# A change to a kernel

A Trainium2 kernel in raw Bass. Each change is traced through the code before it is run; then its result is given, and at the end why.

## The inputs

From the reference program:

~~~python
kernel_name = 'mk_xattn_seq_d2_seqx_r8_ae09c7'
~~~

The reference program's inputs, by name, type and shape:

~~~text
x: float32 [32, 56, 128]
ctx_1024: float32 [32, 1500, 128]
mask_BxS_bf0: bool [32, 56]
L0_xattn_sa_wqkv: float32 [128, 384]
L0_xattn_sa_wproj: float32 [128, 128]
L0_xattn_sa_bproj: float32 [128]
L0_xattn_ed_wkv: float32 [128, 256]
L0_xattn_ed_wq: float32 [128, 128]
L0_xattn_ed_wproj: float32 [128, 128]
L0_xattn_ed_bproj: float32 [128]
L0_xattn_ff_w1: float32 [128, 512]
L0_xattn_ff_b1: float32 [512]
L0_xattn_ff_w2: float32 [512, 128]
L0_xattn_ff_b2: float32 [128]
L0_xattn_ln1_g: float32 [128]
L0_xattn_ln1_b: float32 [128]
L0_xattn_ln2_g: float32 [128]
L0_xattn_ln2_b: float32 [128]
L0_xattn_ln3_g: float32 [128]
L0_xattn_ln3_b: float32 [128]
L1_xattn_Wq: float32 [128, 128]
L1_xattn_bq: float32 [128]
L1_xattn_Wk: float32 [128, 128]
L1_xattn_bk: float32 [128]
L1_xattn_Wv: float32 [128, 128]
L1_xattn_bv: float32 [128]
L1_xattn_Wo: float32 [128, 128]
L1_xattn_bo: float32 [128]
L1_xattn_ln_g: float32 [128]
L1_xattn_ln_b: float32 [128]
~~~

## The kernel

This version passes the check below. Parts that the changes do not touch are left out, as marked.

~~~python
from contextlib import ExitStack, contextmanager
import concourse.bass as bass
from concourse import mybir
from concourse.alu_op_type import AluOpType as ALU
F32 = mybir.dt.float32
F32R = mybir.dt.float32r
U8 = mybir.dt.uint8
ACT = mybir.ActivationFunctionType
AX = mybir.AxisListType
B, T, J, C, H = 32, 56, 1500, 128, 16
D = C // H
FF = 4 * C
GH = 4
G = H // GH
HT = H * T
GT = GH * T
NT = 12
JP = J // NT
JB = J // 3
SM = HT // 128
KROWS = 96 + SM
VH = D + 1
VW = 168
TOK = B * T
PT = 2 * T
NP = B // 2
NU = 8
# ... lines 28 to 34 stand in the diff
    with ExitStack() as stack:
        def sb(name, shape, dt=F32):
            return stack.enter_context(nc.sbuf_tensor(name, shape, dt))
        s = {
            "ident": sb("ident", [128, 128]),
            "head_mask": sb("head_mask", [128, H]),
            "quad_mask": sb("quad_mask", [128, GH]),
            "minus_half": sb("minus_half", [128, NT]),
            "zero_cols": sb("zero_cols", [128, 1]),
            "rows": sb("rows", [PT, 6, C]),
            "cols": sb("cols", [C, 9]),
            "bq_scaled": sb("bq_scaled", [C, 1]),
            "kv_bias": sb("kv_bias", [C, 2]),
            "resid": sb("resid", [PT, B // 2, C]),
            "q_hi": sb("q_hi", [C, TOK], F32R),
            "oT_all": sb("oT_all", [128, GH, TOK]),
        }
        s["q_lo"] = s["oT_all"][:, GH - 1, :]
        s["wq1"] = sb("wq1", [C, C])
        for layer in (0, 1):
            s[f"wk{layer}"] = sb(f"wk{layer}", [C, C])
            s[f"wv{layer}"] = sb(f"wv{layer}", [C, C])
            s[f"wo{layer}"] = sb(f"wo{layer}", [C, C])
        ps = stack.enter_context(nc.psum_tensor("ps", [128, 8, 512], F32))
        with ExitStack() as own:
            for name, shape in (("wqkv", [C, 3 * C]), ("wproj", [C, C]), ("wproj_heads", [C, GH, C]), ("w1", [C, FF]), ("w2", [C, 4, C]),
                                ("ed_wkv", [C, 2 * C]), ("b1_cols", [C, 4]), ("causal", [128, T]),
                                ("causal_low", [128, T]), ("wq0", [C, C]), ("x_all", [PT, NP, C])):
                s[name] = own.enter_context(nc.sbuf_tensor(name, shape, F32))
            s["pad"] = own.enter_context(nc.sbuf_tensor("pad", [128, NP, T], U8))
            setup(nc, s, own, ps, x, mask, w)
            with ExitStack() as inner:
                inputs = {name: inner.enter_context(nc.sbuf_tensor(name, shape, F32)) for name, shape in (
                    ("a_qT", [C, TOK]), ("a_kT", [C, B, T]), ("a_v", [T, B, C]), ("a_x_b", [PT, NP, C]))}
                with ExitStack() as own:
                    projections_and_ff(nc, s, own, ps, inputs)
                with ExitStack() as own:
                    self_attention(nc, s, own, ps, inputs)
        for layer in (0, 1):
            with ExitStack() as own:
                cross_attention(nc, s, own, ps, ctx, layer)
            with ExitStack() as own:
                after_cross(nc, s, own, ps, layer, out)
@contextmanager
def semaphores(nc, prefix, names):
    m = {n: nc.alloc_semaphore(prefix + n) for n in names}
    yield m
    nc.clear_and_free_semaphores(list(m.values()))
    nc.all_engine_barrier()
def wait_alone(eng, gates, sem, value):
    eng.wait_ge(sem, value)
    eng.sem_inc(gates, 1)
COLS = ["L0_xattn_ln1_g", "L0_xattn_ln1_b", "L0_xattn_ln2_g", "L0_xattn_ln2_b", "L0_xattn_ln3_g",
        "L0_xattn_ln3_b", "L1_xattn_bq", "L1_xattn_bk", "L1_xattn_bv"]
LN1_G, LN1_B, LN2_G, LN2_B, LN3_G, LN3_B, BQ, BK, BV = range(9)
ROWS = ["L0_xattn_sa_bproj", "L0_xattn_ed_bproj", "L0_xattn_ff_b2", "L1_xattn_bo", "L1_xattn_ln_g",
        "L1_xattn_ln_b"]
SA_B, ED_B, FF_B2, BO, LN_G, LN_B = range(6)
SCALE = [C ** -0.5, D ** -0.5]
def setup(nc, s, own, ps, x, mask, w):
    m = own.enter_context(semaphores(nc, "su_", ["loaded", "pad_zeroed", "mask_loaded", "consts", "consts_dve", "bias_ready", "folded"]))
    loaded, consts, consts_dve = m["loaded"], m["consts"], m["consts_dve"]
    bias_ready, folded = m["bias_ready"], m["folded"]
    loads = [
        (s["x_all"][:, :, :], x.rearrange("b t d -> (b t) d").rearrange("(n p) d -> p n d", p=PT)),
        (s["wqkv"][:, :], w["L0_xattn_sa_wqkv"]),
        (s["wproj"][:, :], w["L0_xattn_sa_wproj"]),
        (s["w1"][:, :], w["L0_xattn_ff_w1"]),
        (s["w2"][:, :, :], w["L0_xattn_ff_w2"].rearrange("(k p) n -> p k n", p=C)),
        (s["ed_wkv"][:, :], w["L0_xattn_ed_wkv"]),
        (s["wq0"][:, :], w["L0_xattn_ed_wq"]),
        (s["wo0"][:, :], w["L0_xattn_ed_wproj"]),
        (s["wq1"][:, :], w["L1_xattn_Wq"]),
        (s["wk1"][:, :], w["L1_xattn_Wk"]),
# ... lines 109 to 369 left out
def self_attention(nc, s, own, ps, inputs):
# ... lines 371 to 374 left out
    scores, negmax, probs = two("scores", [128, H, T]), two("negmax", [128, H]), two("probs", [128, H, T])
# ... lines 376 to 397 left out
    def divide(pool, j, u):
        pool.wait_ge(*m.done("rden_done", j))
        nc.gpsimd.tensor_tensor(probs[u][:, :, :], probs[u][:, :, :],
# ... lines 401 to 421 left out
    def denominators(dve, j, u):
        dve.wait_ge(*m.done("exped", j))
        nc.vector.tensor_reduce(denom[u][:, :], probs[u][:, :, :], AX.X, ALU.add).then_inc(m["denom_done"], 1)
# ... lines 425 to 462 left out
    def exponential(act, j, u):
        act.wait_ge(*m.done("shifted", j))
        nc.scalar.activation(probs[u][:, :, :], scores[u][:, :, :], ACT.Exp).then_inc(m["exped"], 1)
# ... lines 466 to 488 left out
    def score(pe, j, u):
        pe.wait_ge(*m.done("k_blocked", j))
        pe.wait_ge(*m.done("q_staged", j))
        wait_alone(pe, m["pe_gates"], *m.done("masked", j - 1))
        for half in range(2):
            for w in range(2):
                mm = nc.tensor.matmul(ps[64 * w:64 * w + 64, 4 + half, 0:8 * T], q_pair[u][:, w, :],
                                      kblk[u][:, w, 8 * half:8 * half + 8, :].rearrange("p h t -> p (h t)"),
                                      start=True, stop=True)
        mm.then_inc(m["scored"], 1)
    def turn_probabilities(pe, j, u):
        pe.wait_ge(*m.done("divided", j))
        for k in range(TJ):
            wait_alone(pe, m["pe_gates"], *(m.part("p_read", j, k - 1) if k >= 2 else
                                            m.part("p_read", j - 1, k + TJ - 1)))
            for h in range(TH * k, TH * k + TH):
                mm = nc.tensor.transpose(ps[0:T, k % 2, 128 * (h % TH):128 * (h % TH) + 128], probs[u][:, h, :],
# ... lines 506 to 552 left out
    def scalar_step(act, p, u, has):
# ... lines 554 to 559 left out
        if has(1):
            exponential(act, p + 1, 1 - u)
        if has(-2):
            gain(act, p - 2, u)
            high_queries(act, p - 2, u)
        if has(2):
            stage_values(act, p + 2, u)
    def tensor_step(pe, p, u, has):
        if has(0):
            turn_probabilities(pe, p, u)
        if has(-1):
            project_out(pe, p - 1, 1 - u)
        if has(-2):
            transpose_xhat(pe, p - 2, u)
        if has(2):
            score(pe, p + 2, u)
        if has(-2):
            project_queries(pe, p - 2, u)
        if has(0):
            weigh_values(pe, p, u)
    with nc.Block() as block:
        @block.vector
        def _(dve):
            for u in range(2):
                nc.vector.memset(q_pair[u][:, :, :], 0.0).then_inc(m["prepared"], 1)
            nc.vector.scalar_tensor_tensor(out=bias[:, :, :], in0=s["pad"][:, :, :], scalar=MASKED,
                                           in1=s["causal"][:, :].unsqueeze(1).to_broadcast([128, NP, T]),
                                           op0=ALU.mult, op1=ALU.add).then_inc(m["prepared"], 1)
    with nc.Block() as block:
        @block.vector
        def _(dve):
            run_steps(dve, vector_step, -3, (2, NP - 4), NP + 2, NP)
        @block.gpsimd
        def _(pool):
            run_steps(pool, gpsimd_step, -3, (2, NP - 4), NP + 2, NP)
        @block.scalar
        def _(act):
            run_steps(act, scalar_step, -3, (2, NP - 4), NP + 2, NP)
        @block.tensor
        def _(pe):
            run_steps(pe, tensor_step, -3, (2, NP - 4), NP + 2, NP)
def cross_attention(nc, s, own, ps, ctx, layer):
    def sb(name, shape, dt=F32):
        return own.enter_context(nc.sbuf_tensor(f"c{layer}_{name}", shape, dt))
    raw = [sb(f"raw{u}", [JP, NT, C]) for u in range(2)]
    xhat = [sb(f"xhat{u}", [JP, NT, C]) for u in range(2)] if layer == 0 else raw
    stats = [sb(f"stats{u}", [JP, NT, 6]) for u in range(2)]
    mv = sb("mv", [JP, NT, 2])
    ve = sb("ve", [JP, NT])
    rstd = sb("rstd", [JP, NT])
    ctxT = sb("ctxT", [C, J])
    k_hi = sb("k_hi", [C, J], F32R)
    k_lo = sb("k_lo", [C, J], F32R)
    k_op = [sb(f"k_op{u}", [KROWS, G, J], F32R) for u in range(2)]
    v_op = [sb(f"v_op{u}", [JP, NT, VW]) for u in range(2)]
    q_blk = [sb(f"q_blk{u}", [C, H, T], F32R) for u in range(2)]
    q_parts = [sb(f"q_parts{u}", [96, G, T]) for u in range(2)]
    q_op = [sb(f"q_op{u}", [KROWS, G, GH, T], F32R) for u in range(2)]
    part_max = sb("part_max", [128, SM, 3])
    negmax = sb("negmax", [128, SM])
    probs = [sb(f"probs{u}", [JP, HT]) for u in range(NB)]
    wk, wv = s[f"wk{layer}"], s[f"wv{layer}"]
    k_bias = s["kv_bias"][:, 0:1] if layer == 0 else s["cols"][:, BK:BK + 1]
    names = ["loaded0", "loaded1", "stat", "aggr", "ve_done", "rstd_done", "centred", "normed", "transposed", "ctxT_done",
             "k_projected", "k_hi_done", "k_lo_done", "copied", "q_blk_done", "q_op_done", "max_scored",
             "max_done", "negmax_done", "max_turned", "max_rows", "v_projected", "v_read", "scored", "slot_read",
             "summed", "sums_read", "key_ones", "value_ones", "gates", "q_copied0", "q_copied1"]
    m = own.enter_context(semaphores(nc, f"c{layer}_", names))
    CPY = 3 * G * 16
    NM = 3 * SM
    def loaded(q, u):
        return m[f"loaded{u}"], 8 * (q - u) + 16
    def queries_copied(q, u):
        return m[f"q_copied{u}"], CPY // 2 * (q - u) + CPY
# ... lines 634 to 643 stand in the diff
        if kind == "full":
            return slot(b, TILE_SLOT[n]), TILE_SLOT[n] % 2
        if kind == "no context":
            return slot(b, NO_CTX_SLOT[n]), NO_CTX_SLOT[n] % 2
        return slot(b, n) - 2, n % 2
    def load(sp, q, u):
        sp.dma_start(raw[u][:, :, :].rearrange("p n d -> p (n d)").unsqueeze(1),
                     ctx_rows[:, bass.ds(q, 1), :]).then_inc(m[f"loaded{u}"], 16)
    def copy_keys(sp, q, u, first):
        sp.wait_ge(m["k_hi_done"], 3 * (q + 1))
        sp.wait_ge(m["k_lo_done"], 3 * (q + 1))
        if not first:
            sp.wait_ge(m["slot_read"], slot(q - 2, TILE_SLOT[NT - 1]) + 1)
        for part, src in enumerate((k_hi, k_lo, k_hi)):
            for g in range(G):
                sp.dma_start(k_op[u][32 * part:32 * part + 32, g, :].bitcast(F32),
                             src[32 * g:32 * g + 32, :].bitcast(F32)).then_inc(m["copied"], 16)
    def copy_queries(sp, q, u, first):
        if not first:
            sp.wait_ge(m["q_op_done"], G * (q - 1))
        for part, src in enumerate((s["q_hi"], s["q_hi"], s["q_lo"])):
            for g in range(G):
                rows = src[32 * g:32 * g + 32, bass.ds(q * T, T)]
                sp.dma_start(q_parts[u][32 * part:32 * part + 32, g, :],
                             rows if part == 2 else rows.bitcast(F32)).then_inc(m[f"q_copied{u}"], 16)
    def block_queries(pool, q, u, first):
        if not first:
            pool.wait_ge(m["max_scored"], NM * (q - 1))
        qT = s["q_hi"][:, bass.ds(q * T, T)].bitcast(F32)
        nc.gpsimd.tensor_tensor(q_blk[u][:, :, :], qT.unsqueeze(1).to_broadcast([C, H, T]),
                                s["head_mask"][:, :].unsqueeze(2).to_broadcast([C, H, T]), ALU.mult
                                ).then_inc(m["q_blk_done"], 1)
    def expand_queries(pool, q, u, first):
        if not first:
            pool.wait_ge(m["scored"], NT * (q - 1))
        pool.wait_ge(*queries_copied(q, u))
        for g in range(G):
            parts = q_parts[u][:, g, :]
            nc.gpsimd.tensor_tensor(q_op[u][0:96, g, :, :], parts.unsqueeze(1).to_broadcast([96, GH, T]),
                                    s["quad_mask"][0:96, :].unsqueeze(2).to_broadcast([96, GH, T]),
                                    ALU.mult).then_inc(m["q_op_done"], 1)
    def ones_of_values(pool, u):
        nc.gpsimd.memset(v_op[u][:, :, :], 1.0).then_inc(m["value_ones"], 1)
    def reciprocal_deviation(pool, q):
        pool.wait_ge(m["ve_done"], q + 1)
        nc.gpsimd.tensor_tensor(rstd[:, :], ve[:, :], s["minus_half"][0:JP, :], ALU.pow
                                ).then_inc(m["rstd_done"], 1)
    def normalise_first(dve):
        dve.wait_ge(m["rstd_done"], 1)
        for n in range(NT):
            xh = nc.vector.tensor_scalar(xhat[0][:, n, :], raw[0][:, n, :], mv[:, n, 0:1], rstd[:, n:n + 1],
                                         ALU.subtract, ALU.mult)
        xh.then_inc(m["normed"], 1)
    def normalise(pool, q, u, first):
        reciprocal_deviation(pool, q)
        if not first:
            pool.wait_ge(m["transposed"], 2 * (q - 1))
        nc.gpsimd.tensor_tensor(xhat[u][:, :, :], raw[u][:, :, :],
                                mv[:, :, 0:1].to_broadcast([JP, NT, C]), ALU.subtract
                                ).then_inc(m["centred"], 1)
        pool.wait_ge(m["centred"], q)
        pool.wait_ge(m["rstd_done"], q + 1)
        nc.gpsimd.tensor_tensor(xhat[u][:, :, :], xhat[u][:, :, :],
                                rstd[:, :].unsqueeze(2).to_broadcast([JP, NT, C]), ALU.mult
                                ).then_inc(m["normed"], 1)
    def row_statistics(dve, q, u, tiles):
        if tiles[0] == 0:
            dve.wait_ge(*loaded(q, u))
        for n in tiles:
            nc.vector.bn_stats(stats[u][:, n, :], raw[u][:, n, :]).then_inc(m["stat"], 1)
    def variances(dve, q, u, first):
        if not first:
            dve.wait_ge(m["normed"], q)
        wait_alone(dve, m["gates"], m["stat"], NT * (q + 1))
        for n in range(NT):
            nc.vector.bn_aggr(mv[:, n, :], stats[u][:, n, :]).then_inc(m["aggr"], 1)
        dve.wait_ge(m["aggr"], NT * (q + 1))
        nc.vector.tensor_scalar(ve[:, :], mv[:, :, 1], EPS, None, ALU.add).then_inc(m["ve_done"], 1)
    def low_keys(dve, q, a, first):
        if a == 0 and not first:
            dve.wait_ge(m["copied"], CPY * q)
        dve.wait_ge(m["k_hi_done"], 3 * q + a + 1)
        nc.vector.scalar_tensor_tensor(out=k_lo[:, JB * a:JB * a + JB], in0=ps[:, 4 + a, 0:JB],
                                       scalar=k_bias, in1=k_hi[:, JB * a:JB * a + JB].bitcast(F32),
                                       op0=ALU.add, op1=ALU.subtract).then_inc(m["k_lo_done"], 1)
    def maximum(dve, q, i, first):
        dve.wait_ge(m["max_scored"], NM * q + i + 1)
        if i == 0 and not first:
            dve.wait_ge(m["negmax_done"], q)
        nc.vector.tensor_reduce(part_max[:, i // 3, i % 3:i % 3 + 1], ps[:, 4 + i % 3, 0:JB], AX.X, ALU.max
                                ).then_inc(m["max_done"], 1)
    def join_maxima(dve, q, first):
        dve.wait_ge(m["max_done"], NM * (q + 1))
        if not first:
            dve.wait_ge(m["max_turned"], q)
        nc.vector.tensor_reduce(negmax[:, :], part_max[:, :, :], AX.X, ALU.max, negate=True
                                ).then_inc(m["negmax_done"], 1)
    def maxima_rows(dve, q, u, first):
        if not first:
            dve.wait_ge(m["scored"], NT * (q - 1))
        dve.wait_ge(m["max_turned"], q + 1)
        nc.vector.tensor_tensor(q_op[u][96:KROWS, :, :, :].rearrange("p g h t -> p (g h t)").rearrange(
                                    "p (a n) -> p a n", n=128),
                                ps[0:SM, 6, 0:128].unsqueeze(1).to_broadcast([SM, SM, 128]),
                                s["ident"][0:SM, 0:SM].unsqueeze(2).to_broadcast([SM, SM, 128]),
                                ALU.mult).then_inc(m["max_rows"], 1)
    def read_sums(dve, b, u):
        dve.wait_ge(*queries_copied(b, u))
        dve.wait_ge(m["summed"], NT * (b + 1))
        nc.vector.tensor_copy(s["oT_all"][:, :, bass.ds(b * T, T)],
                              ps[:, 7, 0:GT].rearrange("p (k t) -> p k t", t=T)).then_inc(m["sums_read"], 1)
    def exponential(act, b, u, n, kind, first):
        act.wait_ge(m["scored"], NT * b + n + 1)
        if n >= NB or not first:
            act.wait_ge(m["summed"], NT * b + n + 1 - NB)
        k = tile_slot(b, n, kind)[1]
        nc.scalar.activation(probs[n % NB][:, :].rearrange("p (a n) -> p a n", a=2),
                             ps[0:JP, 2 * k:2 * k + 2, 0:2 * GT], ACT.Exp).then_inc(m["slot_read"], 1)
    def read_ctxT(act, q, part, k):
        act.wait_ge(m["transposed"], 2 * q + part + 1)
        if part == 0:
            nc.scalar.activation(ctxT[:, 0:2 * JB].rearrange("p (a n) -> p a n", a=2),
                                 ps[:, 2 * k:2 * k + 2, 0:JB], ACT.Copy).then_inc(m["slot_read"], 1)
        else:
            nc.scalar.activation(ctxT[:, 2 * JB:3 * JB], ps[:, 2 * k, 0:JB], ACT.Copy).then_inc(m["slot_read"], 1)
    def high_keys(act, q, a, first):
        act.wait_ge(m["k_projected"], 3 * q + a + 1)
        if a == 0 and not first:
            act.wait_ge(m["copied"], CPY * q)
        nc.scalar.activation(k_hi[:, JB * a:JB * a + JB], ps[:, 4 + a, 0:JB], ACT.Identity, bias=k_bias
                             ).then_inc(m["k_hi_done"], 1)
    def ones_of_keys(act, u):
        nc.scalar.activation(k_op[u][96:KROWS, :, :], s["minus_half"][96:KROWS, 0:1].unsqueeze(2).to_broadcast(
                                 [SM, G, J]), ACT.Copy, scale=-2.0).then_inc(m["key_ones"], 1)
    def read_values(act, q, u, part, k, first):
        if part == 0 and not first:
            act.wait_ge(m["summed"], NT * (q - 1))
        act.wait_ge(m["v_projected"], 2 * q + part + 1)
        tiles = 8 - 4 * part
        nc.scalar.activation(v_op[u][:, 8 * part:8 * part + tiles, 0:H * VH].rearrange(
                                 "p n (h e) -> p n h e", e=VH)[:, :, :, 0:D],
                             ps[0:JP, 2 * k:2 * k + tiles // 4, :].rearrange("p b n -> p (b n)").rearrange(
                                 "p (n h d) -> p n h d", n=tiles, d=D), ACT.Copy).then_inc(m["slot_read"], 1)
    def slot_free(pe, index, first):
        if not first:
            pe.wait_ge(m["slot_read"], index - 1)
    def transpose_ctx(pe, q, u, part, index, first):
        k = index[1]
        slot_free(pe, index[0], first)
        if part == 0:
            pe.wait_ge(*source_ready(q, u))
        for n in range(8 * part, 8 + 4 * part):
            mm = nc.tensor.transpose(ps[:, 2 * k + n // 4 - 2 * part, JP * (n % 4):JP * (n % 4) + JP], xhat[u][:, n, :],
                                     s["ident"][0:JP, 0:JP])
        mm.then_inc(m["transposed"], 1)
    def project_keys(pe, q, a, u, first):
        if a < 2:
            pe.wait_ge(m["slot_read"], ctx_read(q, 0))
        else:
            pe.wait_ge(m["slot_read"], ctx_read(q, 1))
        if not first:
            pe.wait_ge(m["max_done"], NM * q - 2 + a)
            if a == 2:
                pe.wait_ge(m["max_rows"], q)
        nc.tensor.matmul(ps[:, 4 + a, 0:JB], wk[:, :], ctxT[:, JB * a:JB * a + JB],
                         start=True, stop=True).then_inc(m["k_projected"], 1)
    def ctx_read(q, part):
        if isinstance(q, int) and q < 2:
            return [1, 2, 5, 6][2 * q + part]
        return slot(q - 2, CTX_SLOT[part]) + 1
    def score_for_max(pe, q, u, i):
        t, a = i // 3, i % 3
        if t == 0:
            pe.wait_ge(m["k_lo_done"], 3 * q + a + 1)
            if a == 0:
                pe.wait_ge(m["q_blk_done"], q + 1)
        else:
            pe.wait_ge(m["max_done"], NM * q + i - 2)
        rows = q_blk[u][:, :, :].rearrange("p h t -> p (h t)")[:, 128 * t:128 * t + 128]
        nc.tensor.matmul(ps[:, 4 + a, 0:JB], rows, k_hi[:, JB * a:JB * a + JB], start=True, stop=True
                         ).then_inc(m["max_scored"], 1)
    def turn_maxima(pe, q):
        pe.wait_ge(m["negmax_done"], q + 1)
        nc.tensor.transpose(ps[0:SM, 6, 0:128], negmax[:, :], s["ident"][:, :]).then_inc(m["max_turned"], 1)
    def project_values(pe, q, part, index, first):
        k = index[1]
        slot_free(pe, index[0], first)
        for n in range(8 * part, 8 + 4 * part):
            mm = nc.tensor.matmul(ps[0:JP, 2 * k + n // 4 - 2 * part, C * (n % 4):C * (n % 4) + C],
                                  ctxT[:, JP * n:JP * n + JP], wv[:, :], start=True, stop=True)
        mm.then_inc(m["v_projected"], 1)
    def score(pe, b, u, n, kind):
        if n == 0:
            pe.wait_ge(m["copied"], CPY * (b + 1))
            pe.wait_ge(m["q_op_done"], G * (b + 1))
            pe.wait_ge(m["max_rows"], b + 1)
        index, k = tile_slot(b, n, kind)
        slot_free(pe, index, False)
        for g in range(G):
            mm = nc.tensor.matmul(ps[0:JP, 2 * k + g // 2, GT * (g % 2):GT * (g % 2) + GT],
                                  k_op[u][:, g, JP * n:JP * n + JP],
                                  q_op[u][:, g, :, :].rearrange("p h t -> p (h t)"), start=True, stop=True)
        mm.then_inc(m["scored"], 1)
    def weighted_sum(pe, b, u, n, kind):
        if n == 0:
            if isinstance(b, int) and b == 0:
                pe.wait_ge(m["slot_read"], 4)
            else:
                pe.wait_ge(m["slot_read"], slot(b - 1, VALUES_SLOT[1]) + 1)
                pe.wait_ge(m["sums_read"], b)
        pe.wait_ge(m["slot_read"], tile_slot(b, n, kind)[0] + 1)
        for c0, c1, v0 in ((0, 3 * T, 0), (3 * T, 4 * T, 3 * VH)):
            for g in range(G):
                mm = nc.tensor.matmul(ps[32 * g:32 * g + 32, 7, c0:c1],
                                      v_op[u][:, n, GH * VH * g + v0:GH * VH * g + v0 + 32],
# ... lines 859 to 865 stand in the diff
        def maxima(count):
# ... lines 867 to 978 stand in the diff
        if kind == "full":
            block_queries(pool, b + 2, u, False)
            if layer == 0:
                normalise(pool, b + 2, u, False)
    def sync_step(sp, b, u, first, kind, more):
        if layer == 0 and more:
            sp.wait_ge(m["normed"], b + 2)
            load(sp, b + 3, 1 - u)
        if kind != "last":
            copy_keys(sp, b + 1, 1 - u, first)
        if kind == "full":
            copy_queries(sp, b + 2, u, False)
    def load_after_transposes(sp, q, u):
        sp.wait_ge(m["transposed"], 2 * (q - 1))
        load(sp, q, u)
    LOOPED = range(2, B - 6)
    def kind_of(b):
        return "last" if b == B - 1 else "no context" if b == B - 2 else "full"
    with nc.Block() as block:
        @block.sync
        def _(sp):
            load(sp, 0, 0)
            load(sp, 1, 1)
            copy_queries(sp, 0, 0, True)
            copy_queries(sp, 1, 1, True)
            if layer == 0:
                sp.wait_ge(m["normed"], 1)
                load(sp, 2, 0)
            else:
                load_after_transposes(sp, 2, 0)
            copy_keys(sp, 0, 0, True)
            if layer == 1:
                load_after_transposes(sp, 3, 1)
            for b in range(0, LOOPED.start):
                sync_step(sp, b, b % 2, b == 0, "full", True)
                if layer == 1:
                    load_after_transposes(sp, b + 4, b % 2)
            with sp.Fori(LOOPED.start, LOOPED.stop, 2) as b:
                for u in range(2):
                    sync_step(sp, b + u, u, False, "full", True)
                    if layer == 1:
                        load_after_transposes(sp, b + u + 4, u)
            for b in range(LOOPED.stop, B):
                sync_step(sp, b, b % 2, False, kind_of(b), b + 3 < B)
                if layer == 1 and b + 4 < B:
                    load_after_transposes(sp, b + 4, b % 2)
        @block.gpsimd
        def _(pool):
            ones_of_values(pool, 0)
            block_queries(pool, 0, 0, True)
            if layer == 0:
                reciprocal_deviation(pool, 0)
            expand_queries(pool, 0, 0, True)
            ones_of_values(pool, 1)
            block_queries(pool, 1, 1, True)
            if layer == 0:
                normalise(pool, 1, 1, True)
            for b in range(0, LOOPED.start):
                gpsimd_step(pool, b, b % 2, b == 0, "full")
            with pool.Fori(LOOPED.start, LOOPED.stop, 2) as b:
                for u in range(2):
                    gpsimd_step(pool, b + u, u, False, "full")
            for b in range(LOOPED.stop, B):
                gpsimd_step(pool, b, b % 2, False, kind_of(b))
        @block.vector
        def _(dve):
            if layer == 0:
                row_statistics(dve, 0, 0, range(NT))
                variances(dve, 0, 0, True)
                row_statistics(dve, 1, 1, range(NT))
                normalise_first(dve)
                variances(dve, 1, 1, False)
            for a in range(3):
                low_keys(dve, 0, a, True)
            for i in range(NM):
                maximum(dve, 0, i, True)
# ... lines 1055 to 1062 stand in the diff
                for u in range(2):
                    vector_step(dve, b + u, u, False, "full", True)
            for b in range(LOOPED.stop, B):
                vector_step(dve, b, b % 2, False, kind_of(b), b + 3 < B)
            read_sums(dve, B - 1, 1)
        @block.scalar
        def _(act):
            ones_of_keys(act, 0)
            read_ctxT(act, 0, 0, 0)
            read_ctxT(act, 0, 1, 1)
            for a in range(3):
                high_keys(act, 0, a, True)
            ones_of_keys(act, 1)
            act.wait_ge(m["value_ones"], 1)
            read_values(act, 0, 0, 0, 0, True)
            read_values(act, 0, 0, 1, 1, True)
            act.wait_ge(m["value_ones"], 2)
# ... lines 1080 to 1085 stand in the diff
                for u in range(2):
                    scalar_step(act, b + u, u, False, "full")
            for b in range(LOOPED.stop, B):
                scalar_step(act, b, b % 2, False, kind_of(b))
        @block.tensor
        def _(pe):
            transpose_ctx(pe, 0, 0, 0, (0, 0), True)
            transpose_ctx(pe, 0, 0, 1, (1, 1), True)
            for a in range(3):
                project_keys(pe, 0, a, 0, True)
            for i in range(NM):
                score_for_max(pe, 0, 0, i)
                if i == 2:
                    project_values(pe, 0, 0, (2, 0), False)
                if i == 5:
                    project_values(pe, 0, 1, (3, 1), False)
                if i == 11:
                    transpose_ctx(pe, 1, 1, 0, (4, 0), False)
                if i == 14:
# ... lines 1105 to 1110 stand in the diff
            with pe.Fori(LOOPED.start, LOOPED.stop, 2) as b:
                for u in range(2):
# ... lines 1113 to 1119 stand in the diff
        return own.enter_context(nc.sbuf_tensor(f"p{layer}_{name}", shape, dt))
    def two(name, shape):
        return [sb(f"{name}{u}", shape) for u in range(2)]
    oT = two("oT", [128, GH, UT])
    rden = two("rden", [PT, UP, G, GH])
    ao = two("ao", [PT, UP, G, GH, D])
    aoT = two("aoT", [C, UT])
    y = two("y", [PT, UP, C])
    yT = two("yT", [C, UT])
    q32 = two("q32", [C, UT])
    stats = two("stats", [PT, UP, 6])
    mv = two("mv", [PT, UP, 2])
    ve = two("ve", [PT, UP])
    rstd = two("rstd", [PT, UP])
    yhat = two("yhat", [PT, UP, C])
    yg = two("yg", [PT, UP, C])
    yb = two("yb", [PT, UP, C])
    names = ["staged", "turned", "rden_done", "ao_done", "ao_tr", "aoT_done", "proj", "y_done", "y_kept",
             "y_tr", "yT_done", "qp", "q_store", "q_hi", "q_low", "st", "ag", "ve_done", "rs",
             "xh", "gained", "offset", "stored0", "stored1", "gates"]
    CREDIT = {"ao_done": 2 * UP, "ao_tr": 1, "proj": 1, "y_tr": 2, "y_kept": 2, "y_done": 1, "q_store": 1,
              "qp": 2, "q_low": 2, "xh": 2 * UP, "gained": 2, "offset": 2, "stored0": 16, "stored1": 16}
    m = own.enter_context(semaphores(nc, f"p{layer}_", names))
    wo = s[f"wo{layer}"]
    v_bias = s["kv_bias"][:, 1:2] if layer == 0 else s["cols"][:, BV:BV + 1]
    wq, q_scale, q_bias = queries(1, s)
    out_pairs = out.rearrange("b t d -> (b t) d").rearrange("(n p) d -> p n d", p=PT)
    def value(name, k):
        return m[name], k + CREDIT.get(name, 0)
    def stage(act, i, u):
        act.wait_ge(*value("turned", UP * (i - 1)))
        nc.scalar.activation(oT[u][:, :, :], s["oT_all"][:, :, bass.ds(i * UT, UT)], ACT.Copy
                             ).then_inc(m["staged"], 1)
    def read_aoT(act, i, u, first):
        act.wait_ge(*value("ao_tr", i + 1))
        if not first:
            act.wait_ge(*value("proj", i - 1))
        nc.scalar.activation(aoT[u][:, :], ps[:, 4 + u, 0:UT], ACT.Identity, bias=v_bias
                             ).then_inc(m["aoT_done"], 1)
    def read_yT(act, i, u):
        act.wait_ge(*value("y_tr", i + 1))
        act.wait_ge(*value("qp", i - 1))
        nc.scalar.activation(yT[u][:, :], ps[:, 7, 0:UT], ACT.Copy).then_inc(m["yT_done"], 1)
    def high_queries(act, i, u):
        act.wait_ge(*value("qp", i + 1))
        act.wait_ge(*value("q_low", i - 1))
        nc.scalar.activation(q32[u][:, :], ps[:, 7, 0:UT], ACT.Identity, bias=q_bias, scale=q_scale
                             ).then_inc(m["q_store"], 1)
        act.wait_ge(*value("q_store", i + 1))
        nc.scalar.activation(s["q_hi"][:, bass.ds(i * UT, UT)], q32[u][:, :], ACT.Copy
                             ).then_inc(m["q_hi"], 1)
    def turn_sums(pe, i, u, first):
        pe.wait_ge(*value("staged", i + 1))
        for p in range(UP):
            if not first:
                pe.wait_ge(*value("ao_done", 2 * UP * (i - 2) + 2 * p + 2))
            for k in range(GH):
                mm = nc.tensor.transpose(ps[0:PT, 2 * u + p, 128 * k:128 * k + 128],
                                         oT[u][:, k, PT * p:PT * p + PT], s["ident"][:, :])
            mm.then_inc(m["turned"], 1)
    def transpose_ao(pe, i, u):
        pe.wait_ge(*value("ao_done", 2 * UP * (i + 1)))
        for p in range(UP):
            mm = nc.tensor.transpose(ps[:, 4 + u, PT * p:PT * p + PT],
                                     ao[u][:, p, :, :, :].rearrange("p g k d -> p (g k d)"),
                                     s["ident"][0:PT, 0:PT])
        mm.then_inc(m["ao_tr"], 1)
    def project_out(pe, i, u):
        pe.wait_ge(*value("aoT_done", i + 1))
        pe.wait_ge(*value("y_done", i))
        for p in range(UP):
            mm = nc.tensor.matmul(ps[0:PT, 6, C * p:C * p + C], aoT[u][:, PT * p:PT * p + PT], wo[:, :],
                                  start=True, stop=True)
# ... lines 1193 to 1379 left out
~~~

## The check

Each version is built for the chip and then run in the instruction-level simulator with its race detector on. The run must end, and the outputs must be finite and agree with the reference within bounds. A version can fail by a data race, a semaphore race, a deadlock, NaN or inf, wrong values, a read of memory that it has not written, or a refusal by the build. The simulator fills memory that was never written with NaN and refuses most reads of bytes that still belong to an earlier tile.

## Change 1, to the kernel above

~~~diff
--- before.py
+++ after.py
@@ -28,7 +28,7 @@
 UT = TOK // NU
 UP = UT // PT
 UB = B // NU
-NB = 6
+NB = 8
 EPS = 1e-5
 MASKED = -1e30
 def build(nc, x, ctx, mask, w, out):
@@ -634,10 +634,10 @@
     source_ready = (lambda q, u: (m["normed"], q + 1)) if layer == 0 else loaded
     ctx_rows = ctx.rearrange("b (p n) d -> p b (n d)", p=JP)
     PROLOGUE_SLOTS, ITEM_SLOTS = 6, 16
-    TILE_SLOT = [0, 1, 2, 3, 5, 6, 7, 8, 10, 11, 13, 14]
-    VALUES_SLOT = [4, 9]
-    CTX_SLOT = [12, 15]
-    NO_CTX_SLOT = TILE_SLOT[:10] + [12, 13]
+    TILE_SLOT = [0, 1, 2, 3, 4, 6, 7, 9, 10, 12, 13, 14]
+    VALUES_SLOT = [5, 8]
+    CTX_SLOT = [11, 15]
+    NO_CTX_SLOT = TILE_SLOT[:9] + [11, 12, 13]
     def slot(b, k):
         return PROLOGUE_SLOTS + ITEM_SLOTS * b + k
     def tile_slot(b, n, kind):
@@ -859,7 +859,6 @@
                                       probs[n % NB][:, GT * g + c0:GT * g + c1],
                                       start=(n == 0 and c0 == 0), stop=(n == NT - 1), skip_group_check=True)
         mm.then_inc(m["summed"], 1)
-    EARLY_TILES, LATE_TILES = range(0, 7), range(7, NT)
     def tensor_step(pe, b, u, first, kind):
         prepare, ahead = kind != "last", kind == "full"
         done = iter(range(NM))
@@ -867,112 +866,105 @@
             if prepare:
                 for _ in range(count):
                     score_for_max(pe, b + 1, 1 - u, next(done))
-        if prepare:
-            project_keys(pe, b + 1, 1, 1 - u, False)
         score(pe, b, u, 0, kind)
         if prepare:
             project_keys(pe, b + 1, 2, 1 - u, False)
         maxima(1)
         score(pe, b, u, 1, kind)
         score(pe, b, u, 2, kind)
-        maxima(1)
         if not first:
-            for n in range(8, NT):
+            for n in range(6, NT):
                 weighted_sum(pe, b - 1, 1 - u, n, "no context" if kind == "last" else "full")
         score(pe, b, u, 3, kind)
         maxima(2)
+        score(pe, b, u, 4, kind)
+        maxima(2)
         if prepare:
             project_values(pe, b + 1, 0, (slot(b, VALUES_SLOT[0]), VALUES_SLOT[0] % 2), False)
-        score(pe, b, u, 4, kind)
-        maxima(3)
-        for n in range(0, 4):
-            weighted_sum(pe, b, u, n, kind)
+        maxima(2)
         score(pe, b, u, 5, kind)
         maxima(2)
         score(pe, b, u, 6, kind)
-        maxima(2)
-        score(pe, b, u, 7, kind)
         maxima(1)
         if prepare:
             project_values(pe, b + 1, 1, (slot(b, VALUES_SLOT[1]), VALUES_SLOT[1] % 2), False)
-        maxima(1)
+        maxima(2)
+        score(pe, b, u, 7, kind)
         score(pe, b, u, 8, kind)
         maxima(3)
-        score(pe, b, u, 9, kind)
+        for n in range(0, 6):
+            weighted_sum(pe, b, u, n, kind)
+        maxima(2)
         if ahead:
             transpose_ctx(pe, b + 2, u, 0, (slot(b, CTX_SLOT[0]), CTX_SLOT[0] % 2), False)
         maxima(2)
+        score(pe, b, u, 9, kind)
+        maxima(2)
         score(pe, b, u, 10, kind)
-        maxima(2)
+        if ahead:
+            project_keys(pe, b + 2, 0, u, False)
         score(pe, b, u, 11, kind)
-        maxima(1)
-        for n in range(4, 8):
-            weighted_sum(pe, b, u, n, kind)
-        if ahead:
-            transpose_ctx(pe, b + 2, u, 1, (slot(b, CTX_SLOT[1]), CTX_SLOT[1] % 2), False)
         if prepare:
             turn_maxima(pe, b + 1)
         if ahead:
-            project_keys(pe, b + 2, 0, u, False)
+            transpose_ctx(pe, b + 2, u, 1, (slot(b, CTX_SLOT[1]), CTX_SLOT[1] % 2), False)
+            project_keys(pe, b + 2, 1, u, False)
         assert not prepare or next(done, None) is None
     def scalar_step(act, b, u, first, kind):
         prepare, ahead = kind != "last", kind == "full"
-        if prepare:
-            high_keys(act, b + 1, 1, False)
         exponential(act, b, u, 0, kind, first)
         if prepare:
             high_keys(act, b + 1, 2, False)
-        for n in range(1, 4):
+        for n in range(1, 5):
             exponential(act, b, u, n, kind, first)
         if prepare:
             read_values(act, b + 1, 1 - u, 0, VALUES_SLOT[0] % 2, first)
-        for n in range(4, 8):
+        for n in range(5, 7):
             exponential(act, b, u, n, kind, first)
         if prepare:
             read_values(act, b + 1, 1 - u, 1, VALUES_SLOT[1] % 2, first)
-        for n in range(8, 10):
+        for n in range(7, 9):
             exponential(act, b, u, n, kind, first)
         if ahead:
             read_ctxT(act, b + 2, 0, CTX_SLOT[0] % 2)
-        for n in range(10, NT):
+        for n in range(9, 11):
             exponential(act, b, u, n, kind, first)
         if ahead:
+            high_keys(act, b + 2, 0, False)
+        exponential(act, b, u, 11, kind, first)
+        if ahead:
             read_ctxT(act, b + 2, 1, CTX_SLOT[1] % 2)
-            high_keys(act, b + 2, 0, False)
+            high_keys(act, b + 2, 1, False)
     def vector_step(dve, b, u, first, kind, more):
         prepare, ahead = kind != "last", kind == "full"
-        late, early = ahead and layer == 0, more and layer == 0
         def statistics_ahead(tiles):
-            if early:
+            if more and layer == 0:
                 row_statistics(dve, b + 3, 1 - u, tiles)
         def maxima(tiles):
             if prepare:
                 for i in tiles:
                     maximum(dve, b + 1, i, False)
-        if late:
-            row_statistics(dve, b + 2, u, LATE_TILES)
         if prepare:
-            low_keys(dve, b + 1, 1, False)
             low_keys(dve, b + 1, 2, False)
-        statistics_ahead(EARLY_TILES[0:1])
-        maxima(range(0, 2))
-        if late:
+        maxima(range(0, 1))
+        if ahead and layer == 0:
             variances(dve, b + 2, u, False)
-        maxima(range(2, 4))
+        maxima(range(1, 12))
         if not first:
             read_sums(dve, b - 1, 1 - u)
-        statistics_ahead(EARLY_TILES[1:2])
-        maxima(range(4, 14))
-        statistics_ahead(EARLY_TILES[2:3])
-        maxima(range(14, 18))
-        statistics_ahead(EARLY_TILES[3:4])
-        maxima(range(18, NM))
+        maxima(range(12, 13))
+        statistics_ahead(range(0, 3))
+        maxima(range(13, NM))
         if prepare:
             join_maxima(dve, b + 1, False)
+        statistics_ahead(range(3, 5))
+        if prepare:
             maxima_rows(dve, b + 1, 1 - u, first)
-        statistics_ahead(EARLY_TILES[4:7])
         if ahead:
             low_keys(dve, b + 2, 0, False)
+        statistics_ahead(range(5, NT))
+        if ahead:
+            low_keys(dve, b + 2, 1, False)
     def gpsimd_step(pool, b, u, first, kind):
         if kind != "last":
             expand_queries(pool, b + 1, 1 - u, first)
@@ -1055,8 +1047,9 @@
             join_maxima(dve, 0, True)
             maxima_rows(dve, 0, 0, True)
             if layer == 0:
-                row_statistics(dve, 2, 0, EARLY_TILES)
+                row_statistics(dve, 2, 0, range(NT))
             low_keys(dve, 1, 0, False)
+            low_keys(dve, 1, 1, False)
             for b in range(0, LOOPED.start):
                 vector_step(dve, b, b % 2, b == 0, "full", True)
             with dve.Fori(LOOPED.start, LOOPED.stop, 2) as b:
@@ -1080,6 +1073,7 @@
             read_ctxT(act, 1, 0, 0)
             read_ctxT(act, 1, 1, 1)
             high_keys(act, 1, 0, False)
+            high_keys(act, 1, 1, False)
             for b in range(0, LOOPED.start):
                 scalar_step(act, b, b % 2, b == 0, "full")
             with act.Fori(LOOPED.start, LOOPED.stop, 2) as b:
@@ -1105,6 +1099,7 @@
                     transpose_ctx(pe, 1, 1, 1, (5, 1), False)
             turn_maxima(pe, 0)
             project_keys(pe, 1, 0, 1, False)
+            project_keys(pe, 1, 1, 1, False)
             pe.wait_ge(m["key_ones"], 2)
             for b in range(0, LOOPED.start):
                 tensor_step(pe, b, b % 2, b == 0, "full")
@@ -1113,7 +1108,7 @@
                     tensor_step(pe, b + u, u, False, "full")
             for b in range(LOOPED.stop, B):
                 tensor_step(pe, b, b % 2, False, kind_of(b))
-            for n in range(8, NT):
+            for n in range(6, NT):
                 weighted_sum(pe, B - 1, 1, n, "last")
 def after_cross(nc, s, own, ps, layer, out):
     def sb(name, shape, dt=F32):
~~~

### Trace

1. Hunks in order.
 - `NB` 6 to 8: `probs` gets two more buffers, `probs[n % NB]` and `n + 1 - NB` change.
 - The four slot tables: bank pairs 0-1 and 2-3, `slot_read` targets.
 - `EARLY_TILES, LATE_TILES` removed.
 - `tensor_step`: `project_keys(.., 1)` moves to the previous step's end, the maxima are respread, the weighted sums are split 6 and 6.
 - `scalar_step`: reads follow the new slots; `high_keys(b + 2, 1)` moves to the end.
 - `vector_step`: statistics of one item in one step, `low_keys(b + 2, 1)` at the end.
 - Prologue: `range(NT)` statistics, and `low_keys`, `high_keys`, `project_keys` (1, 1) added.
 - Tail sums: `range(6, NT)`.

2. Space. One `probs` is HT*4 = 896*4 = 3584 B, so growth is 7168 B. The shared tensors add to 51380 B per partition. Layer 0 of cross attention, with eight `probs` (28672) and `k_op` (48000) the largest, adds to 152384 B. The total is 203764 B, against about 208 KiB usable by the Trainium skill's SBUF page. About 9 KB remain, so the allocation fits.

3. Do slots agree between TensorE and ScalarE? TensorE's order is tiles 0-4 (slots 0-4), values 0 (5), tiles 5, 6 (6, 7), values 1 (8), tiles 7, 8 (9, 10), context 0 (11), tiles 9, 10, 11 (12, 13, 14), context 1 (15). ScalarE reads exps 0-4, values 0, exps 5, 6, values 1, exps 7, 8, context 0, exps 9, 10, 11, context 1. The sequences match. At b = 30 the context slots vanish, and `TILE_SLOT[:9] + [11, 12, 13]` uses 14 slots, as `slot(b, n) - 2` for b = 31 expects.

4. Maxima count. 1+2+2+2+2+1+2+3+2+2+2 = 21 = NM, so the `assert` holds. On VectorE the ranges 0, 1-11, 12, 13-20 also make 21.

5. Banks 4 to 6. Does `project_keys(b + 2, 1)` overwrite bank 5 too early? With q = b+2 it waits `max_done` at 21q - 1, so index 19, the last user of bank 5, has been read. For a = 0 the count 21q - 2 covers index 18. `turn_maxima` uses bank 6 and the next `project_keys(.., 2)` waits `max_rows`. These close.

6. `k_hi` and `k_lo`. `high_keys(b + 2, 0)` waits `copied` at CPY*(b+2), so the item b+1 copies are finished, and waits `k_projected`, incremented by a matmul after all 21 maxima of b+1. The Trainium skill's TensorE page says matmuls complete in program order, so `k_hi` is free. The a = 1 column follows on the same queues, and `low_keys` waits `k_hi_done` at 3q+2. Order of increments (b+1, 2), (b+2, 0), (b+2, 1) stays monotone, and the prologue supplies (1, 0) and (1, 1).

7. Statistics. `variances(b + 2)` waits `stat` at 12*(b+3); all twelve now come in step b-1, or the prologue for item 2. `load(b + 3)` waits `normed` at b+2, given by the `normalise(b + 1)` of the earlier step. No cycle appears. No use of the removed names remains in the printed lines.

8. Does the larger ring deadlock? In step 0, exponential 8 waits `summed` at 1, which is `weighted_sum(0, 0)`, issued after score 8. Score 8 has index slot 10 and waits for slot 8, read before exponential 7. Exponential 11 waits `summed` at 4, given by tiles 0 to 5. The order advances. In a later step exponential 2 waits 12b - 5, and TensorE issues the b-1 tiles 6-11 after score 2, which itself needs only exponential 0. No cycle here.

9. Is `probs[n % NB]` still a ring across items? The write is `nc.scalar.activation(probs[n % NB]...)` after `act.wait_ge(m["summed"], NT * b + n + 1 - NB)`. The index uses n within the item, while the wait counts globally. With NB = 6, 12 is a multiple of 6 and the user six tiles before is the one in the same buffer. With NB = 8, item 0 uses buffers 0-7 for tiles 0-7 and 0-3 for tiles 8-11. Item 1 begins again at buffer 0, whose last user is tile 8 of item 0, only four tiles earlier.

10. Values at b = 1. Exponential (1, 0) waits `summed` >= 12+0+1-8 = 5, that is `weighted_sum(0, 4)`. It writes `probs[0]`, which holds tile 8 of item 0, needing `summed` >= 9. Exponential (1, 1) waits 6 and writes `probs[1]` (tile 9, needing 10). Exponential (1, 2) waits 7 over tile 10, and (1, 3) waits 8 over tile 11.

11. Does some other wait order them? Step 0 on TensorE sums only `range(0, 6)`. Tiles 6-11 of item 0 are summed in step 1, after scores 0, 1 and 2 of item 1. Exponential (1, 0) also waits `scored` >= 13, which does not cover those sums. Score (1, 2) waits `slot_read` >= index - 1, i.e. slot(1, 0) read, so exponential (1, 0) has completed before `weighted_sum(0, 8)`. That sum reads item 1's tile 0: an ordered overwrite, hence wrong values.

12. For (1, 1): it waits `scored` >= 14 and `summed` >= 6. `weighted_sum(0, 9)` waits `slot_read` only at `tile_slot(0, 9)` + 1, and score (1, 2)'s wait stops at slot(1, 0). So ScalarE's write of `probs[1]` and TensorE's read of it in `weighted_sum(0, 9)` have nothing between them in either direction. The same holds for (1, 2) against tile 10 (`summed` 7 only) and (1, 3) against tile 11 (`summed` 8 only). The Trainium skill's overview states that engines run in parallel and synchronise only through semaphores.

13. Within one item the wait is right: tile 8 over tile 0 waits `summed` 12b+1. Only the wrap between items fails, and it recurs at each b from 1, in the loop and at b = 31.

14. Weighing. Build and space close, slots and key banks close, and no cycle was found. The ring of eight does not divide twelve tiles. An unordered write and read of `probs[1]` is met at item 1 of layer 0 on every schedule, so the race detector should stop the run there. The wrong sums of step 11 would show only when outputs are compared, later. The forecast is a data race on `probs`.

Verdict before the run: it fails with a data race (chance of passing: 3 in 100).

### Result

The version failed with a data race.

~~~text
RaceCondition: Single-core race (core 0)
READ(c0_probs1) without proper synchronization with prior op WRITE(c0_probs1) which is Activation instruction #273, but this READ is only synchronized with Activation instructions through #271.
Prior Instruction I-3995 : ACT Activation wait:S[c0_summed]>=6 out=[dt.float32@c0_probs1_set:[[896, 125], [1, 896]]] in=[dt.float32@ps_set+1024:[[4096, 125], [512, 2], [1, 448]], 0, 1, 0] func=ActivationFunctionType.Exp  update:S[c0_slot_read]++1
Current Instruction I-4921 :  PE Matmult wait:S[c0_slot_read]>=19 out=[dt.float32@ps_set+3584:[[4096, 32], [1, 168]]] in=[dt.float32@c0_probs1_set:[[896, 125], [1, 168]], dt.float32@c0_v_op0_set+1512:[[2016, 125], [1, 32]]] start_tensor_calc=False stop_tensor_calc=False tile_size=(128, 32) tile_position=(0, 0) 
~~~

## Trying a fix

Steps 9 to 12 found it. I-3995 is exponential (1, 1) writing `probs1` after `summed` 6; I-4921, gated by `slot_read` 19, is `weighted_sum(0, 9)` reading it. The repair must index buffers by the count that the wait uses: `(NT * u + n) % NB`.

~~~diff
--- before.py
+++ after.py
@@ -758,5 +758,5 @@
             act.wait_ge(m["summed"], NT * b + n + 1 - NB)
         k = tile_slot(b, n, kind)[1]
-        nc.scalar.activation(probs[n % NB][:, :].rearrange("p (a n) -> p a n", a=2),
+        nc.scalar.activation(probs[(NT * u + n) % NB][:, :].rearrange("p (a n) -> p a n", a=2),
                              ps[0:JP, 2 * k:2 * k + 2, 0:2 * GT], ACT.Exp).then_inc(m["slot_read"], 1)
     def read_ctxT(act, q, part, k):
@@ -857,5 +857,5 @@
                 mm = nc.tensor.matmul(ps[32 * g:32 * g + 32, 7, c0:c1],
                                       v_op[u][:, n, GH * VH * g + v0:GH * VH * g + v0 + 32],
-                                      probs[n % NB][:, GT * g + c0:GT * g + c1],
+                                      probs[(NT * u + n) % NB][:, GT * g + c0:GT * g + c1],
                                       start=(n == 0 and c0 == 0), stop=(n == NT - 1), skip_group_check=True)
         mm.then_inc(m["summed"], 1)
~~~

Two items hold 24 tiles, three turns of eight buffers, and `u` is the item's parity in every printed call, the final sums included. Each buffer's last user is then exactly eight tiles back, which the `summed` wait covers. No count, wait or space changes. The remaining risk is a second fault in the moved keys or statistics, hidden until now; the slot, bank and `copied` waits recount cleanly, so a pass is likely. Chance of passing: 90 in 100.

The patched version passed the check.

The pass confirms that `probs` indexed over 24 tiles fits the waits, and the check finds no second fault in it; the patched version was not run on a chip. It cures the fault and gives up nothing: eight buffers, the new slots and the 6 and 6 split of the sums stay. "The repair must index buffers" is too strong: summing item 0's tiles 8 to 11 earlier, with a longer `summed` wait, would also order them.

## Why change 1 failed

The rule comes from the code: the wait `NT * b + n + 1 - NB` counts tiles over all items, while `probs[n % NB]` restarts with every item, so the two agree only if `NB` divides `NT`. With `NB` = 6 it did. A chip would be harmed too (not run): even the ordered write of `probs[0]` by (1, 0) precedes the sum of tile 8 of item 0.

The trace in hindsight. The forecast was right. Steps 9 to 12 decided it, and step 12 names the pair the message reports.

One part of step 12 needs correction: "The same holds for" ... "(1, 3) against tile 11". Exponential (1, 3) waits `scored` >= 12 + 3 + 1 = 16, and score (1, 3) is issued after the sums of tiles 6 to 11 of item 0. Matmuls complete in program order, as step 6 notes, so that write follows the read. The pairs (1, 1) and (1, 2) stand.

The overwrite of step 11 is gone in the patched version, where (1, 0) writes `probs[4]`. Its pass also fits the closings on space, slots, banks and deadlock. The verdict rested on no left-out line.

To carry over. When the depth of a buffer ring changes, check that the new depth divides the tiles per item, that the index counts globally as the wait does, or that other waits reach each buffer's last user; then run the first tiles of the second item by hand, noting which earlier sums each wait covers.
